# Transformer block: conditioned norms, causal attention, gated expert feed-forward

A Trainium2 kernel in raw Bass, and a series of changes to it. Each change is traced through the code, then its result is given.

`plan` turns the computation into one list, `steps`, and gives each step in `ACT_STAGES` or `VEC_STAGES` one or two of the seven banks of `ps`; every engine walks that same list and runs its own branches. The tensor engine fills banks, the scalar and vector engines drain them, and the semaphores `act_filled`, `act_drained`, `vec_filled` and `vec_drained` count those fills and drains by slot. Queries and keys lie in `q_stack` and `k_stack` as 112 rows of bf16 product pieces plus two rows that carry the softmax shift. For each of the ten items n, which are half the heads of one query block, `max_t` copies the shift into `max_row` and two DMAs move it to `q_stack`, counted on `max_in[n]`. The scalar engine drains `scores` into the `PROB_BUFS` slots of `probs`, gpsimd masks the diagonal tiles there, and `probs_v` follows.

## The inputs

The reference program's inputs, by name, type and shape:

~~~text
L0_attn_hidden_states: float32 [1, 2048, 128]
L0_attn_Wq: float32 [128, 128]
L0_attn_Wk: float32 [128, 128]
L0_attn_Wv: float32 [128, 128]
L0_ffn_gate_W: float32 [8, 128]
L0_ffn_expert_W: float32 [8, 128, 128]
L0_ffn_out_W: float32 [128, 128]
L0_c: float32 [1, 128]
L0_wmod: float32 [128, 768]
~~~

## The kernel

This version passes the check below. Parts that the changes do not touch are left out, as marked.

~~~python
from contextlib import ExitStack
import concourse.bass as bass
from concourse import mybir
F32 = mybir.dt.float32
BF16 = mybir.dt.bfloat16
ALU = mybir.AluOpType
ACT = mybir.ActivationFunctionType
AX = mybir.AxisListType
P = 128
S, D = 2048, 128
NH = 8
HD = D // NH
NE = 8
TOP_P = 0.3
EPS = 1e-5
GATE_FLOOR = 0.25
NT = S // P
TG = 4
GROUP = TG * P
NG = S // GROUP
HALF = 4
BLOCKS = [(0, 4), (4, 4), (8, 4), (12, 2), (14, 2)]
NB = len(BLOCKS)
GATE_STEPS = 6
NI = 2 * NB
VW = 32
PRODUCTS = [(0, 0), (0, 1), (0, 2), (1, 0), (1, 1), (1, 2), (2, 0)]
NPR = len(PRODUCTS)
ROWS = NPR * HD
SHIFT_ROWS = 2
SCORE_SCALE = HD ** -0.5
MASKED = -(2.0 ** 100)
BANKS = 7
PROB_BUFS = 4
PREPARED_AFTER = {2: 1, 3: 2}
WARM = (11, 1, 2, 8)
FILL_TO_TAKE = 250
TAKE_TO_FILL = 360
ROWS_TO_SCORES = 1500
STACKS_TO_MAXIMA = 1800
PROBS_V_PASSES = 500
KEEP_PAIR = 50
FIRST_ROWS_EARLY = 300
BIAS = (0, 0, 0, 0, 400, 0)
BACKLOG = {"act": 0.45, "vec": 0.15, "pool": 0, "sp": 0}
BANK = 512
ACT_STAGES = {"spread", "weights", "ffn_weights", "norm_t", "values", "max_t", "scores", "norm2_t"}
VEC_STAGES = {"modulation", "expert_out", "project", "maxima", "context_t", "logits", "ffn"}
PAIR_STAGES = {"modulation", "maxima", "ffn"}
def item_batches():
    return [(n, j) for n in range(NI) for j in range(sum(BLOCKS[n // 2]))]
def score_width(n, j):
    first, tiles = BLOCKS[n // 2]
    return (tiles - max(0, j - first)) * P
def maxima_width(n, i, c):
    return min(BANK, (BLOCKS[n // 2][0] + i + 1) * P - c * BANK)
def score_slots(n):
    return BLOCKS[n // 2][1]
def key_chunks(n):
    return BLOCKS[n // 2][0] // TG + 1
def maxima_units(n):
    return [("maxima", n, i, e, c) for i in range(BLOCKS[n // 2][1]) for e in range(HALF // 2)
            for c in range(key_chunks(n))]
def token_stats(name, k):
    return [("tile_stats", name, k), ("mean_var", name, k), (name, k)]
def stack_loads(g):
    return [("store", g)] + [("stack", g, r) for r in sorted(range(NPR), key=lambda r: 2 in PRODUCTS[r])]
def prepare(g):
    return (token_stats("stats", g) + [("normalize", g), ("norm_t", g), ("project", g, 1), ("project", g, 0),
                                       ("middle", g, 1), ("middle", g, 0)] + stack_loads(g) + [("values", g)])
def finish(k):
    return (token_stats("stats2", k) + [("normalize2", k), ("norm2_t", k), ("logits", k), ("gate_shift", k)]
            + [("gate", k, m) for m in range(GATE_STEPS)] + [("ffn", k)])
def estimate(s, batches):
    kind = s[0]
    if kind == "scores":
        n, j = batches[s[1]]
        w = score_width(n, j) * HALF // score_slots(n)
        mask = [("pool", 600)] if j >= BLOCKS[n // 2][0] and s[2] == score_slots(n) - 1 else []
        return w / 2.4 + 3, [("act", w / 1.2 + 51)] + mask, 200
    if kind == "maxima":
        w = maxima_width(s[1], s[2], s[4])
        return w / 1.2 + 6 + (110 if s[4] == key_chunks(s[1]) - 1 else 0), [("vec", 2 * w * 1.042 + 65)], 200
    if kind == "probs_v":
        return score_width(*batches[s[1]]) * 4 / 2.4 + 80, [], PROBS_V_PASSES
    if kind == "middle":
        return 0, [("act", 520), ("pool", 1113) if s[1] else ("vec", 600)], 200
    if kind == "warm":
        return 213 * s[1], [], 0
    pe, takers, passes = {
        "silu": (0, [("vec", 1100)], 200), "spread_zeros": (0, [("pool", 2300)], 0),
        "spread_rows": (0, [("pool", 4400)], 0),
        "constants": (0, [("pool", 6800)], 0),
        "weights": (330, [("act", 370)], 200), "ffn_weights": (110, [("act", 220)], 200),
        "modulation": (440, [("vec", 470)], 200), "expert_out": (430, [("vec", 340)], 200),
        "gates": (0, [("vec", 1300)], 200), "spread": (640, [("act", 480)], 200),
        "tile_stats": (0, [("vec", 800)], 100), "mean_var": (0, [("vec", 300)], 100),
        "stats": (0, [("vec", 150), ("pool", 1000)], 200), "stats2": (0, [("vec", 150), ("pool", 1000)], 200),
        "normalize": (0, [("act", 1600)], 200), "normalize2": (0, [("act", 1600)], 200),
        "norm_t": (430, [("act", 620)], 200), "norm2_t": (430, [("act", 620)], 200),
        "project": (855, [("act", 480), ("vec", 600)], 200),
        "values": (860, [("act", 480)], 200),
        "max_reduce": (0, [("vec", 100)], 100), "max_high": (0, [("vec", 80)], 100),
        "max_sum": (0, [("vec", 90)], 100), "context_add": (0, [("vec", 350)], 100),
        "max_t": (220, [("act", 680)], ROWS_TO_SCORES),
        "store": (0, [("sp", 1700)], 2400), "stack": (0, [("sp", 950)], 0), "context": (0, [("act", 480)], 200),
        "context_t": (430, [("vec", 650)], 200), "logits": (30, [("vec", 450)], 300),
        "gate_shift": (0, [("act", 200)], 200), "gate": (0, [("vec", 95)], 100),
        "ffn": (1720, [("vec", 2100)], 200)}[kind]
    if kind in ("context", "context_t", "context_add"):
        share = BLOCKS[s[1] // 2][1] / TG
    elif kind in ("tile_stats", "mean_var") and s[1] == "stats2":
        share = BLOCKS[s[2]][1] / TG
    elif kind in ("normalize2", "norm2_t", "ffn"):
        share = BLOCKS[s[1]][1] / TG
    else:
        share = 1
    return pe * share, [(engine, ns * share) for engine, ns in takers], passes
def plan():
    batches = item_batches()
    maxima = [maxima_units(n) for n in range(NI)]
    last_batch = {n: b for b, (n, _) in enumerate(batches)}
    fixed = [("warm", WARM[0]), ("spread_zeros",)] + token_stats("stats", 0)
    fixed += [("silu",), ("normalize", 0), ("weights",), ("modulation",), ("ffn_weights",), ("spread_rows",)]
    fixed += token_stats("stats", 1)
    fixed += [("gates",), ("warm", WARM[1]),
             ("norm_t", 0), ("warm", WARM[2]), ("project", 0, 1), ("project", 0, 0), ("constants",),
             ("middle", 0, 1), ("middle", 0, 0), ("normalize", 1), ("expert_out",), ("warm", WARM[3])]
    spreads = [("spread", h, qk) for h in range(NH) for qk in (1, 0)]
    by_pair = [[m for m in maxima[n] if m[3] == e] for n in range(2) for e in range(2)]
    fixed += spreads[0:4] + [("norm_t", 1)] + spreads[4:6]
    fixed += [("project", 1, 1), ("project", 1, 0), ("middle", 1, 1), ("middle", 1, 0)]
    for m, spread in zip(by_pair[0], spreads[6:8] + spreads[8:10]):
        fixed += [m, spread]
    fixed += stack_loads(1)[:1]
    for m, spread in zip(by_pair[1], spreads[10:12] + [("values", 0), ("values", 1)]):
        fixed += [m, spread]
    maxima_stream = by_pair[2] + spreads[12:16] + by_pair[3] + [m for n in range(2, NI) for m in maxima[n]]
    streams = [[], [(name, n) for n in range(NI) for name in ("max_reduce", "max_high", "max_sum", "max_t")],
               stack_loads(1)[1:] + prepare(2) + prepare(3), maxima_stream,
               [("probs_v", b) for b in range(len(batches))],
               [("scores", b, e) for b, (n, _) in enumerate(batches) for e in range(score_slots(n))]]
    before = {("tile_stats", "stats", g): ("max_sum", n) for g, n in PREPARED_AFTER.items()}
    for n in range(NI):
        before[("max_reduce", n)] = maxima[n][-1]
        before[("max_high", n)] = ("max_reduce", n)
        before[("max_sum", n)] = ("max_high", n)
        before[("max_t", n)] = ("max_sum", n)
        before[("context", n)] = ("probs_v", last_batch[n])
        before[("context_t", n)] = ("context", n)
# ... lines 151 to 156 left out
    order, banks, last_users = [], {}, {}
    done, now = {}, {"pe": 0.0, "act": 0.0, "vec": 0.0, "pool": 0.0, "sp": 0.0}
    empty = [0.0] * BANKS
    user = [None] * BANKS
    def ready(s):
        if s[0] == "scores":
            needs = [("max_t", batches[s[1]][0])] + ([("probs_v", s[1] - PROB_BUFS)] if s[1] >= PROB_BUFS else [])
        elif s[0] == "probs_v":
            n, j = batches[s[1]]
# ... lines 166 to 175 left out
        if s[0] == "stack":
            return max(done[needs[0]], now["sp"] - 500)
        late = STACKS_TO_MAXIMA if s[0] == "maxima" and chunk else 0
        return max([done[m] for m in needs] + [0.0]) + late
    def choose_banks(s):
        if s[0] in PAIR_STAGES:
            first = min(range(0, BANKS - 1, 2), key=lambda b: max(empty[b:b + 2]))
            return [first, first + 1]
        if s[0] in ACT_STAGES or s[0] in VEC_STAGES:
            def cost_of(b):
                at = max(empty[b], now["pe"])
                return at + (KEEP_PAIR if b < BANKS - 1 and empty[b ^ 1] <= now["pe"] else 0), empty[b]
            return [min(range(BANKS), key=cost_of)]
        return []
    def place(s, start, used):
# ... lines 191 to 194 left out
        for engine, ns in takers:
            hears = FILL_TO_TAKE if on_pe or engine in ("pool", "sp") else 0
            now[engine] = end = max(now[engine], end + hears) + ns
            if engine not in ("pool", "sp"):
                taken_out = end
        banks[s] = used
# ... lines 201 to 227 left out
def block_kernel(nc, x_in, wq_in, wk_in, wv_in, gate_w_in, expert_w_in, out_w_in, c_in, wmod_in, out):
    steps, banks_of, last_users = plan()
    batches = item_batches()
    last_batch = {n: b for b, (n, _) in enumerate(batches)}
    act_slot = {s: k for k, s in enumerate([s for s in steps if s[0] in ACT_STAGES])}
    vec_slot = {s: k for k, s in enumerate([s for s in steps if s[0] in VEC_STAGES])}
    diagonal = [b for b, (n, j) in enumerate(batches) if j >= BLOCKS[n // 2][0]]
    def first_query(b):
        n, j = batches[b]
        return max(0, j - BLOCKS[n // 2][0]) * P
    def masks_until(b):
        return sum(1 for d in diagonal if d <= b)
    with ExitStack() as ctx:
        def sb(name, shape, dt):
            return ctx.enter_context(nc.sbuf_tensor(name, shape, dt))
        def sem(name):
            return ctx.enter_context(nc.semaphore(name))
        ps = ctx.enter_context(nc.psum_tensor("ps", [P, BANKS, BANK], F32))
        ctx_ps = ctx.enter_context(nc.psum_tensor("ctx_ps", [P, BANK], F32))
# ... lines 247 to 280 left out
        left = sb("left", [P, 2, GROUP], F32)
        q_stack = sb("q_stack", [P, NH, S], BF16)
        k_stack = sb("k_stack", [P, NH, S], BF16)
        v_aug = sb("v_aug", [P, NT, NH, VW], F32)
        part_max = sb("part_max", [P, 2, TG, HALF, NG], F32)
        neg_max = sb("neg_max", [P, TG * HALF], F32)
        max_piece = sb("max_piece", [P, 2, TG, SHIFT_ROWS, HALF], BF16)
        max_row = sb("max_row", [SHIFT_ROWS * HALF, 2, GROUP], BF16)
        spread = sb("spread", [P, 2, 3, NH, NPR, HD], BF16)
        probs = sb("probs", [P, PROB_BUFS, HALF, GROUP], F32)
        ctx_t = sb("ctx_t", [P, 2, GROUP], F32)
        ctx_norm = sb("ctx_norm", [P, TG, HALF * HD], F32)
        sum_inv = sb("sum_inv", [P, TG, HALF], F32)
        h2_t = sb("h2_t", [P, GROUP], F32)
        top = sb("top", [P, TG], F32)
# ... lines 296 to 304 left out
        scratch = nc.dram_tensor("piece_scratch", (3, 2, D, S), BF16, kind="Internal").ap()
# ... lines 306 to 312 left out
        act_filled = sem("act_filled")
        act_drained = sem("act_drained")
        vec_filled = sem("vec_filled")
        vec_drained = sem("vec_drained")
# ... lines 317 to 330 left out
        max_ready = sem("max_ready")
        max_in = [sem(f"max_in{n}") for n in range(NI)]
        masked = sem("masked")
        pv_done = sem("pv_done")
# ... lines 335 to 337 left out
        CONSTS = dict(ident=2, ones=3, half_neg=4, spread=5 + 2 * NPR, ident_bf=7 + 2 * NPR,
# ... lines 339 to 343 left out
        def wait_normed(engine, k, tiles):
            before = sum(norm_tiles[m][1] for m in range(k) if by_vec_norm[m] == by_vec_norm[k])
            engine.wait_ge(vec_normed if by_vec_norm[k] else act_normed, before + tiles)
        x_tiles = x_in.rearrange("b (t p) d -> p (b t) d", p=P)
        out_tiles = out.rearrange("b (t p) d -> p (b t) d", p=P)
        block = ctx.enter_context(nc.Block())
        @block.sync
        def _(sp):
            for g in range(NG):
                sp.dma_start(x_sb[:, TG * g:TG * g + TG, :],
                             x_tiles[:, TG * g:TG * g + TG, :]).then_inc(x_in_sem[g], 16)
                if g == 0:
                    for k, w in ((2, wv_in), (3, out_w_in)):
                        sp.dma_start(w_sb[:, k, :], w).then_inc(w_in, 16)
                    sp.dma_start(gate_w[:, :], gate_w_in).then_inc(w_in, 16)
            sp.dma_start(expert_w[:, :, :], expert_w_in[0:2].rearrange("e h d -> h e d")).then_inc(expert_in, 16)
            sp.wait_ge(const_ready, CONSTS["ones_row"])
            sp.dma_start(k_stack[ROWS:ROWS + SHIFT_ROWS, :, :],
                         ones_row[:, :].unsqueeze(1).broadcast_to([SHIFT_ROWS, NH, S])).then_inc(ones_in, 16)
            for step in steps:
                if step[0] == "store":
                    g = step[1]
                    cols = slice(g * GROUP, (g + 1) * GROUP)
                    for k in range(3):
                        sp.wait_ge(piece_ready[k], 2 * g + 2)
                        sp.dma_start(scratch[k, :, :, cols].rearrange("a p c -> p a c"),
                                     piece[k][:, :, cols]).then_inc(stored[g] if k < 2 else stored_lo[g], 16)
                elif step[0] == "stack":
                    _, g, r = step
                    cols = slice(g * GROUP, (g + 1) * GROUP)
                    sp.wait_ge(stored[g], 32)
                    if 2 in PRODUCTS[r]:
                        sp.wait_ge(stored_lo[g], 16)
                    for qk, stack in enumerate((q_stack, k_stack)):
                        sp.dma_start(stack[r * HD:(r + 1) * HD, :, cols],
                                     scratch[PRODUCTS[r][qk], qk, :, cols].rearrange("(h p) c -> p h c", p=HD)
                                     ).then_inc(stack_in[g], 16)
                elif step[0] == "ffn":
                    first, tiles = BLOCKS[step[1]]
                    sp.wait_ge(vec_drained, vec_slot[step] + 1)
                    sp.dma_start(out_tiles[:, first:first + tiles, :],
                                 result[:, step[1] % 2, 0:tiles]).then_inc(out_stored[step[1]], 16)
            for k in range(NB):
                sp.wait_ge(out_stored[k], 16)
        @block.gpsimd
        def _(pool):
            pool.memset(ident[:, :], 0.0).then_inc(const_ready, 1)
            pool.wait_ge(const_ready, 1)
            pool.affine_select(out=ident[:, :], in_=ident[:, :], compare_op=ALU.not_equal, fill=1.0, base=0,
                               pattern=[[-1, P]], channel_multiplier=1).then_inc(const_ready, 1)
            pool.memset(ones[:, :], 1.0).then_inc(const_ready, 1)
            pool.memset(half_neg[:, :], -0.5).then_inc(const_ready, 1)
            for step in steps:
                if step[0] in ("stats", "stats2"):
                    k = norm_no[step]
                    if k == 0:
                        pool.wait_ge(const_ready, CONSTS["half_neg"])
                    pool.wait_ge(var_ready, k + 1)
                    if k >= 2:
                        wait_normed(pool, k - 2, norm_tiles[k - 2][1])
                    tiles = norm_tiles[k][1]
                    pool.tensor_tensor(rstd[:, k % 2, 0:tiles], var_eps[:, k % 2, 0:tiles], half_neg[:, 0:tiles],
                                       ALU.pow).then_inc(rstd_ready if by_vec_norm[k] else pool_order, 1)
                    if by_vec_norm[k]:
                        continue
                    pool.wait_ge(pool_order, k + 1 - sum(by_vec_norm[:k]))
                    pool.tensor_tensor(norm_shift[:, k % 2, 0:tiles], neg_mean[:, k % 2, 0:tiles],
                                       rstd[:, k % 2, 0:tiles], ALU.mult).then_inc(rstd_ready, 1)
                elif step[0] == "spread_zeros":
                    pool.memset(spread[:, :, :, :, :, :].rearrange("p a k h r d -> p (a k h r d)").bitcast(F32),
                                0.0).then_inc(const_ready, 1)
# ... lines 415 to 441 left out
                elif step[0] == "scores" and step[1] in diagonal and step[2] == score_slots(batches[step[1]][0]) - 1:
                    b = step[1]
                    q0 = first_query(b)
                    part = probs[:, b % PROB_BUFS, :, q0:q0 + P]
                    pool.wait_ge(act_drained, act_slot[step] + 1)
                    pool.affine_select(out=part, in_=part, compare_op=ALU.is_ge, fill=0.0, base=0,
                                       pattern=[[0, HALF], [1, P]], channel_multiplier=-1).then_inc(masked, 1)
        @block.scalar
        def _(act):
            def drained(instruction):
                instruction.then_inc(act_drained, 1)
            act.dma_start(c_col[:, :], c_in.rearrange("a d -> d a")).then_inc(c_loaded, 16)
            act.dma_start(wmod[:, :, :], wmod_in.rearrange("d (s n) -> d s n", s=6)).then_inc(mod_in, 16)
# ... lines 455 to 458 left out
            for step in steps:
                if step in act_slot:
                    k = act_slot[step]
                    bank = ps[:, banks_of[step][0], :]
                    act.wait_ge(act_filled, k + 1)
                if step[0] == "scores":
                    _, b, e = step
                    n = batches[b][0]
                    q0, tiles = first_query(b), BLOCKS[n // 2][1]
                    heads = HALF // score_slots(n)
                    if b >= PROB_BUFS:
                        act.wait_ge(pv_done, b - PROB_BUFS + 1)
# ... lines 471 to 473 left out
                elif step[0] == "spread":
                    _, h, qk = step
                    drained(act.copy((q_stack, k_stack)[qk][0:ROWS, h, 0:GROUP], bank[0:ROWS, :]))
                elif step[0] == "weights":
                    drained(act.copy(w_t[:, :, :], bank[:, 0:3 * D].rearrange("p (w n) -> p w n", w=3)))
# ... lines 479 to 481 left out
                elif step[0] in ("normalize", "normalize2") and not by_vec_norm[norm_no[("stats" + step[0][9:], step[1])]]:
                    k = norm_no[("stats" + step[0][9:], step[1])]
                    if k >= 2:
                        name, h = norms[k - 2]
                        act.wait_ge(act_filled, act_slot[("norm" + name[5:] + "_t", h)] + 1)
                    act.wait_ge(rstd_ready, k + 1)
                    first, tiles = norm_tiles[k]
                    for t in range(tiles):
                        act.activation(normed[:, k % 2, t, :], x_sb[:, first + t, :], ACT.Identity,
                                       scale=rstd[:, k % 2, t:t + 1],
                                       bias=norm_shift[:, k % 2, t:t + 1]).then_inc(act_normed, 1)
                elif step[0] == "middle":
                    _, g, qk = step
                    act.wait_ge(vec_drained, vec_slot[("project", g, qk)] + 1)
                    act.copy(piece[1][:, qk, g * GROUP:(g + 1) * GROUP], left[:, qk, :]).then_inc(piece_ready[1], 1)
                elif step[0] == "norm_t":
                    g = step[1]
                    act.wait_ge(vec_drained, vec_slot[("modulation",)] + 1)
                    drained(act.activation(h_t[:, g * GROUP:(g + 1) * GROUP], bank, ACT.Identity,
                                           scale=mod_col[:, 2:3], bias=mod_col[:, 0:1]))
                elif step[0] == "project":
                    _, g, qk = step
                    act.wait_ge(vec_filled, vec_slot[step] + 1)
                    act.copy(piece[0][:, qk, g * GROUP:(g + 1) * GROUP],
                             ps[:, banks_of[step][0], :]).then_inc(piece_ready[0], 1)
                elif step[0] == "values":
                    g = step[1]
                    act.wait_ge(const_ready, CONSTS["v_one"])
                    drained(act.copy(v_aug[:, TG * g:TG * g + TG, :, 0:HD],
                                     bank.rearrange("p (t h d) -> p t h d", t=TG, h=NH)))
                elif step[0] == "max_t":
                    n = step[1]
                    if n >= 2:
                        act.wait_ge(max_in[n - 2], 16 * SHIFT_ROWS)
                    (tile, tiles), first = BLOCKS[n // 2], HALF * (n % 2)
                    rows = bank.bitcast(BF16)[0:SHIFT_ROWS * HALF, 0:tiles * P]
                    drained(act.copy(max_row[:, n % 2, 0:tiles * P], rows))
                    act.wait_ge(act_drained, act_slot[step] + 1)
                    for a in range(SHIFT_ROWS):
                        act.dma_start(q_stack[ROWS + a:ROWS + a + 1, first:first + HALF, tile * P:(tile + tiles) * P],
                                      max_row[HALF * a:HALF * (a + 1), n % 2, 0:tiles * P]).then_inc(max_in[n], 16)
                elif step[0] == "context":
                    n = step[1]
                    act.wait_ge(pv_done, last_batch[n] + 1)
                    if n >= 2:
                        act.wait_ge(vec_filled, vec_slot[("context_t", n - 2)] + 1)
                    queries = BLOCKS[n // 2][1] * P
                    act.copy(ctx_t[:, n % 2, 0:queries], ctx_ps[:, 0:queries]).then_inc(ctx_copied, 1)
                elif step[0] == "norm2_t":
                    g = step[1]
                    if g:
                        act.wait_ge(vec_filled, vec_slot[("ffn", g - 1)] + 1)
                    queries = BLOCKS[g][1] * P
                    drained(act.activation(h2_t[:, 0:queries], bank[:, 0:queries], ACT.Identity,
                                           scale=mod_col[:, 3:4], bias=mod_col[:, 1:2]))
                elif step[0] == "gate_shift":
                    g = step[1]
                    act.wait_ge(vec_drained, vec_slot[("logits", g)] + 1)
                    tiles = BLOCKS[g][1]
                    act.activation(gate_e[:, 0:tiles, :], shifted[:, 0:tiles, :], ACT.Exp).then_inc(gate_exp, 1)
        @block.vector
        def _(dve):
            chain = [0]
            made = {}
            def make(step, instruction):
                chain[0] += 1
                instruction.then_inc(vec_order, 1)
                made[step] = chain[0]
            def link(instruction):
                chain[0] += 1
                instruction.then_inc(vec_order, 1)
                dve.wait_ge(vec_order, chain[0])
            dve.memset(zeros[:, :], 0.0).then_inc(zeros_ready, 1)
            for step in steps:
# ... lines 556 to 564 left out
                elif step[0] == "tile_stats":
                    k = norm_no[step[1:]]
                    first, tiles = norm_tiles[k]
                    if step[1] == "stats":
                        dve.wait_ge(x_in_sem[step[2]], 16)
                    else:
                        dve.wait_ge(vec_order, made[("context_add", 2 * step[2] + 1)])
                    for t in range(tiles):
                        instruction = dve.bn_stats(bn[:, k % 2, t, :], x_sb[:, first + t, :])
                    make(step, instruction)
                elif step[0] == "mean_var":
# ... lines 576 to 589 left out
                elif step[0] in ("normalize", "normalize2") and by_vec_norm[norm_no[("stats" + step[0][9:], step[1])]]:
                    k = norm_no[("stats" + step[0][9:], step[1])]
                    if k >= 2:
                        name, h = norms[k - 2]
                        dve.wait_ge(act_filled, act_slot[("norm" + name[5:] + "_t", h)] + 1)
                    dve.wait_ge(rstd_ready, k + 1)
                    first, tiles = norm_tiles[k]
                    for t in range(tiles):
                        dve.tensor_scalar(normed[:, k % 2, t, :], x_sb[:, first + t, :], mean_var[:, k % 2, t, 0:1],
                                          rstd[:, k % 2, t:t + 1], ALU.subtract, ALU.mult).then_inc(vec_normed, 1)
                elif step[0] == "silu":
# ... lines 601 to 610 left out
                elif step[0] == "gates":
# ... lines 612 to 616 left out
                    link(dve.scalar_tensor_tensor(gates[:, :, :], gate_size[:, :, :], GATE_FLOOR, gate_sign[:, :, :],
                                                  ALU.max, ALU.mult))
                    dve.wait_ge(act_drained, act_slot[("weights",)] + 1)
                    dve.tensor_tensor(wv_gated[:, :], w_t[:, 2, :], gates[:, 0, :],
                                      ALU.mult).then_inc(gates_ready, 1)
# ... lines 622 to 636 left out
                elif step[0] == "max_reduce":
                    n = step[1]
                    tiles = BLOCKS[n // 2][1]
                    dve.wait_ge(vec_drained, vec_slot[maxima_units(n)[-1]] + 1)
                    make(step, dve.tensor_reduce(neg_max[:, 0:tiles * HALF],
                                                 part_max[:, n % 2, 0:tiles, :, 0:key_chunks(n)].rearrange(
                                                     "p i e c -> p (i e) c"), AX.X, ALU.max, negate=True))
                elif step[0] in ("max_high", "max_sum"):
                    n = step[1]
                    tiles = BLOCKS[n // 2][1]
                    whole = neg_max[:, 0:tiles * HALF].rearrange("p (i e) -> p i e", e=HALF)
                    pieces = max_piece[:, n % 2, 0:tiles]
                    if step[0] == "max_high":
                        dve.wait_ge(vec_order, made[("max_reduce", n)])
                        if n >= 2:
                            dve.wait_ge(act_filled, act_slot[("max_t", n - 2)] + 1)
                        make(step, dve.tensor_copy(pieces[:, :, 0, :], whole))
                    else:
# ... lines 655 to 657 left out
                elif step[0] == "context_t":
                    n = step[1]
                    tiles = BLOCKS[n // 2][1]
                    heads = banks[:, 0, 0:tiles * P].rearrange("p (t h v) -> p t h v", t=tiles, h=HALF)
                    link(dve.reciprocal(sum_inv[:, 0:tiles, :], heads[:, :, :, HD]))
                    dve.tensor_tensor(ctx_norm[:, 0:tiles, :].rearrange("p t (h d) -> p t h d", h=HALF),
                                      heads[:, :, :, 0:HD],
                                      sum_inv[:, 0:tiles, :].unsqueeze(3).broadcast_to([P, tiles, HALF, HD]),
                                      ALU.mult).then_inc(vec_drained, 1)
                elif step[0] == "context_add":
                    n = step[1]
                    (first, tiles), feature = BLOCKS[n // 2], (n % 2) * HALF * HD
                    dve.wait_ge(vec_drained, vec_slot[("context_t", n)] + 1)
                    part = x_sb[:, first:first + tiles, feature:feature + HALF * HD]
                    make(step, dve.tensor_tensor(part, part, ctx_norm[:, 0:tiles, :], ALU.add))
                elif step[0] == "logits":
# ... lines 674 to 705 left out
                elif step[0] == "ffn":
                    g = step[1]
                    first, tiles = BLOCKS[g]
                    dve.wait_ge(vec_order, made[("gate", g, GATE_STEPS - 1)])
                    if g >= 2:
                        dve.wait_ge(out_stored[g - 2], 16)
                    flat = banks.rearrange("p b (t e d) -> p (b t) e d", t=TG // 2, e=2)
                    for t in range(tiles):
                        instruction = dve.scalar_tensor_tensor(
                            result[:, g % 2, t, :], flat[:, t, 0, :], expert_scale[:, t, 0:1], x_sb[:, first + t, :],
                            ALU.mult, ALU.add)
                    link(instruction)
# ... lines 718 to 727 left out
        def _(pe):
            def wait_spread(h):
                pe.wait_ge(act_drained, act_slot[("spread", h, 0)] + 1)
            for step in steps:
                if step in act_slot:
# ... lines 733 to 739 left out
                if by_act:
                    pe.wait_ge(act_drained, max(by_act))
                if by_vec:
                    pe.wait_ge(vec_drained, max(by_vec))
                last = None
                if step[0] == "scores":
# ... lines 746 to 749 left out
                    if j == 0 and e == 0:
                        pe.wait_ge(max_in[n], 16 * SHIFT_ROWS)
                        if n == 0:
                            pe.wait_ge(ones_in, 16)
# ... lines 754 to 779 left out
                elif step[0] == "probs_v":
# ... lines 781 to 783 left out
                    q0, queries = first_query(b), tiles * P
                    pe.wait_ge(act_drained, act_slot[("scores", b, score_slots(n) - 1)] + 1)
                    if b in diagonal:
                        pe.wait_ge(masked, masks_until(b))
                    if j % TG == 0 and j // TG == first // TG:
                        pe.wait_ge(act_drained, act_slot[("values", j // TG)] + 1)
                    if j == 0 and n:
                        pe.wait_ge(ctx_copied, n)
# ... lines 792 to 823 left out
                elif step[0] == "expert_out":
                    pe.wait_ge(expert_in, 16)
                    pe.wait_ge(act_drained, act_slot[("ffn_weights",)] + 1)
                    for m in range(2):
                        last = pe.matmul(banks[:, 0, m * D:(m + 1) * D], expert_w[:, m, :], out_w_t[:, :],
# ... lines 829 to 834 left out
                elif step[0] == "project":
                    _, g, qk = step
                    pe.wait_ge(act_drained, act_slot[("norm_t", g)] + 1)
                    last = pe.matmul(banks[:, 0, :], w_t[:, qk, :], h_t[:, g * GROUP:(g + 1) * GROUP],
                                     start=True, stop=True)
# ... lines 840 to 858 left out
                elif step[0] == "logits":
                    g = step[1]
                    pe.wait_ge(act_drained, act_slot[("norm2_t", g)] + 1)
                    for t in range(BLOCKS[g][1]):
                        last = pe.matmul(banks[:, 0, t * NE:(t + 1) * NE], h2_t[:, t * P:(t + 1) * P], gate_w_t[:, :],
# ... lines 864 to 872 left out
_INS = ["L0_attn_hidden_states", "L0_attn_Wq", "L0_attn_Wk", "L0_attn_Wv", "L0_ffn_gate_W", "L0_ffn_expert_W",
        "L0_ffn_out_W", "L0_c", "L0_wmod"]
def kernel(**inputs):
# ... lines 876 to 880 left out
    for name in _INS:
        a = np.ascontiguousarray(inputs[name])
        arrays[f"in_{name}"] = a
        args.append(nc.dram_tensor(f"in_{name}", a.shape, mybir.dt.from_np(a.dtype), kind="ExternalInput").ap())
    out = nc.dram_tensor("out_x", (1, S, D), F32, kind="ExternalOutput").ap()
# ... lines 886 to 889 left out
~~~

## The check

Each version is built for the chip and then run in the instruction-level simulator with its race detector on. The run must end, and the outputs must be finite and agree with the reference within bounds. A version can fail by a data race (a PSUM bank conflict among them), a semaphore race, a deadlock, NaN or inf, wrong values, a read of memory that it has not written, or a refusal by the build. The simulator fills memory that was never written with NaN and refuses most reads of bytes that still belong to an earlier tile.

## Change 1, to the kernel above

~~~diff
--- before.py
+++ after.py
@@ -102,7 +102,7 @@
         "values": (860, [("act", 480)], 200),
         "max_reduce": (0, [("vec", 100)], 100), "max_high": (0, [("vec", 80)], 100),
         "max_sum": (0, [("vec", 90)], 100), "context_add": (0, [("vec", 350)], 100),
-        "max_t": (220, [("act", 680)], ROWS_TO_SCORES),
+        "max_t": (220, [("act", 480), ("sp", 1200)], ROWS_TO_SCORES),
         "store": (0, [("sp", 1700)], 2400), "stack": (0, [("sp", 950)], 0), "context": (0, [("act", 480)], 200),
         "context_t": (430, [("vec", 650)], 200), "logits": (30, [("vec", 450)], 300),
         "gate_shift": (0, [("act", 200)], 200), "gate": (0, [("vec", 95)], 100),
@@ -378,6 +378,13 @@
                         sp.dma_start(stack[r * HD:(r + 1) * HD, :, cols],
                                      scratch[PRODUCTS[r][qk], qk, :, cols].rearrange("(h p) c -> p h c", p=HD)
                                      ).then_inc(stack_in[g], 16)
+                elif step[0] == "max_t":
+                    n = step[1]
+                    (tile, tiles), first = BLOCKS[n // 2], HALF * (n % 2)
+                    sp.wait_ge(act_drained, act_slot[step] + 1)
+                    for a in range(SHIFT_ROWS):
+                        sp.dma_start(q_stack[ROWS + a:ROWS + a + 1, first:first + HALF, tile * P:(tile + tiles) * P],
+                                     max_row[HALF * a:HALF * (a + 1), n % 2, 0:tiles * P]).then_inc(max_in[n], 16)
                 elif step[0] == "ffn":
                     first, tiles = BLOCKS[step[1]]
                     sp.wait_ge(vec_drained, vec_slot[step] + 1)
@@ -513,13 +520,9 @@
                     n = step[1]
                     if n >= 2:
                         act.wait_ge(max_in[n - 2], 16 * SHIFT_ROWS)
-                    (tile, tiles), first = BLOCKS[n // 2], HALF * (n % 2)
+                    tiles = BLOCKS[n // 2][1]
                     rows = bank.bitcast(BF16)[0:SHIFT_ROWS * HALF, 0:tiles * P]
                     drained(act.copy(max_row[:, n % 2, 0:tiles * P], rows))
-                    act.wait_ge(act_drained, act_slot[step] + 1)
-                    for a in range(SHIFT_ROWS):
-                        act.dma_start(q_stack[ROWS + a:ROWS + a + 1, first:first + HALF, tile * P:(tile + tiles) * P],
-                                      max_row[HALF * a:HALF * (a + 1), n % 2, 0:tiles * P]).then_inc(max_in[n], 16)
                 elif step[0] == "context":
                     n = step[1]
                     act.wait_ge(pv_done, last_batch[n] + 1)
~~~

The change moves the `max_t` DMAs from `max_row` into `q_stack` from the scalar engine's queue to the sync engine's, and edits the `max_t` entry of `estimate` to match. Two things are to be checked: whether every wait ahead of `max_t` in the sync queue can be met without that step's `max_in[n]`, and whether `max_row` is rewritten only after the DMAs reading it have completed.

Ahead of `max_t` n the sync queue holds its opening loads, a wait on `const_ready`, which gpsimd raises, earlier `max_t` steps, and `store`, `stack` and `ffn` steps. `store` waits for `piece_ready[k]` at 2g + 2, fed by `project` and `middle`, which `prepare`, or `fixed` for g = 1, lists before it. `stack` waits for the sync queue's own stores, and `ffn` waits for `vec_slot[step] + 1`, a count of steps up to itself. In `ready`, `scores` needs `("max_t", batches[s[1]][0])`, so the tensor wait on `max_in[n]` stands after `max_t` n in `steps`. The scalar wait on it stands in `max_t` n + 2, later in the same stream. Nothing ahead of `max_t` n depends on `max_in[n]`.

`max_row` has two slots, chosen by `n % 2`. Sync issues its two DMAs after `act_drained` reports the copy, and each adds 16 to a semaphore used by that n alone, 32 in all. The scalar engine next writes the slot at n + 2, behind `act.wait_ge(max_in[n - 2], 16 * SHIFT_ROWS)`. That is the full 32, so both reads have finished before the rewrite.

Verdict: it passes the check.

Result: the version passed the check.

## Change 2, on top of change 1

~~~diff
--- before.py
+++ after.py
@@ -102,7 +102,7 @@
         "values": (860, [("act", 480)], 200),
         "max_reduce": (0, [("vec", 100)], 100), "max_high": (0, [("vec", 80)], 100),
         "max_sum": (0, [("vec", 90)], 100), "context_add": (0, [("vec", 350)], 100),
-        "max_t": (220, [("act", 480), ("sp", 1200)], ROWS_TO_SCORES),
+        "max_t": (220, [("act", 680)], ROWS_TO_SCORES),
         "store": (0, [("sp", 1700)], 2400), "stack": (0, [("sp", 950)], 0), "context": (0, [("act", 480)], 200),
         "context_t": (430, [("vec", 650)], 200), "logits": (30, [("vec", 450)], 300),
         "gate_shift": (0, [("act", 200)], 200), "gate": (0, [("vec", 95)], 100),
~~~

The change sets the `max_t` entry of `estimate` back to 680 ns of the scalar engine and no sync time, while the sync engine still issues the DMAs. Two things are to be checked: whether the step order from `plan` leaves no engine waiting in a cycle through `max_in[n]`, and whether the waits on `act_drained` and `vec_drained` protect each bank of `ps` under that plan.

`estimate` feeds times to `plan`; what must precede what is set elsewhere. In `ready`, `scores` needs `("max_t", batches[s[1]][0])`, looked up as `done[m]`, and one stream lists `max_t` for n = 0 to 9. So `max_t` n stands in `steps` before both waits on `max_in[n]`, the tensor one in `scores` and the scalar one in `max_t` n + 2. Sync posts it at `max_t` n after `act_drained` reaches `act_slot[step] + 1`, a count of steps up to that one. Each link through `max_in[n]` points backwards in the one list all engines walk, so no cycle closes.

`act_slot` and `vec_slot` number the same `steps` that come with `banks_of` and `last_users`. Before a fill the tensor engine waits for `max(by_act)` on `act_drained` and `max(by_vec)` on `vec_drained`. For `max_t` the increment sits on the copy that reads the bank; the DMAs read `max_row`. The Trainium skill's page "PSUM — Partial Sum Buffer" states that ScalarE and VectorE queues are strict FIFO, so a count covers its slot and all earlier ones.

Verdict: it passes the check.

Result: the version passed the check.

## Change 3, on top of change 2

~~~diff
--- before.py
+++ after.py
@@ -520,9 +520,13 @@
                     n = step[1]
                     if n >= 2:
                         act.wait_ge(max_in[n - 2], 16 * SHIFT_ROWS)
-                    tiles = BLOCKS[n // 2][1]
+                    (tile, tiles), first = BLOCKS[n // 2], HALF * (n % 2)
                     rows = bank.bitcast(BF16)[0:SHIFT_ROWS * HALF, 0:tiles * P]
                     drained(act.copy(max_row[:, n % 2, 0:tiles * P], rows))
+                    act.wait_ge(act_drained, act_slot[step] + 1)
+                    for a in range(SHIFT_ROWS):
+                        act.dma_start(q_stack[ROWS + a:ROWS + a + 1, first:first + HALF, tile * P:(tile + tiles) * P],
+                                      max_row[HALF * a:HALF * (a + 1), n % 2, 0:tiles * P]).then_inc(max_in[n], 16)
                 elif step[0] == "context":
                     n = step[1]
                     act.wait_ge(pv_done, last_batch[n] + 1)
~~~

The change gives the scalar engine's `max_t` branch a wait and DMAs from `max_row` into `q_stack`, while the sync engine's `max_t` branch stays as it is. Two things are to be checked: whether a wait for `16 * SHIFT_ROWS` on `max_in[n]` covers every DMA that increments it, and whether all writes to the same rows of `q_stack` are ordered against each other.

For one n the sync branch issues two DMAs and the scalar branch two more, each with `.then_inc(max_in[n], 16)`. That makes 64 counts against waits for `16 * SHIFT_ROWS` = 32. Both access patterns have 4 as slowest dimension above 1, so by the Trainium skill's page "DMA: Bandwidth & Descriptors" each DMA runs on four engines and the sequencer posts the other 12 at once. Four DMAs can post 48 before any data lands, so the wait does not cover them.

At n = 0 both branches write `q_stack` rows 112 and 113, heads 0 to 3, columns 0 to 511. Each side waits for `act_drained` at `act_slot[step] + 1`, and neither waits for the other's DMA. Nothing orders the two queues, so the two writes of row 112 form a data race. They carry the same bytes, so this overlap alone would leave the right values; the short count could do harm, by letting `scores` read early. The overlap is met first: both queues issue after the same copy, and readers wait for counts these DMAs post.

Verdict: it fails with a data race.

Result: the version failed with a data race.

~~~text
RaceCondition: Single-core race (core 0)
WRITE(q_stack) without proper synchronization with prior op WRITE(q_stack) that updates max_in0 to 16, but this WRITE only waited on max_in0 >= 0. Both are SDMA packets (numbered per (queue, engine) ring, over the whole run, in the order their producers registered them): prior is packets on HWDGE queue of SP (qSPDynamicHW) engines 0,1,2,3 (#18 on engine 0); current is packets on HWDGE queue of Activation (qActDynamicHW) engines 0,1,2,3 (#4 on engine 0): different DMA queues, and nothing but a waited semaphore orders packets across queues. Remedy: wait the earlier DMA's semaphore before issuing [cut]
[cut]
~~~

## Change 4, to the kernel above

~~~diff
--- before.py
+++ after.py
@@ -102,7 +102,7 @@
         "values": (860, [("act", 480)], 200),
         "max_reduce": (0, [("vec", 100)], 100), "max_high": (0, [("vec", 80)], 100),
         "max_sum": (0, [("vec", 90)], 100), "context_add": (0, [("vec", 350)], 100),
-        "max_t": (220, [("act", 680)], ROWS_TO_SCORES),
+        "max_t": (220, [("act", 480), ("sp", 1200)], ROWS_TO_SCORES),
         "store": (0, [("sp", 1700)], 2400), "stack": (0, [("sp", 950)], 0), "context": (0, [("act", 480)], 200),
         "context_t": (430, [("vec", 650)], 200), "logits": (30, [("vec", 450)], 300),
         "gate_shift": (0, [("act", 200)], 200), "gate": (0, [("vec", 95)], 100),
~~~

The change has `estimate` charge `max_t` 480 ns of the scalar engine and 1200 ns of the sync engine, while the scalar engine still issues its DMAs. Two things are to be checked: whether the step order that `plan` returns lets every engine's waits be met, and whether each bank of `ps` is refilled only after its last user in that plan has drained it.

The scalar branch still waits for 32 on `max_in[n - 2]`, copies into `max_row` and issues both DMAs itself, behind its own `act_drained` count. Sync has no `max_t` branch; the 1200 ns enter `now["sp"]`, which `ready` uses for `stack` as `now["sp"] - 500`. Times move steps, but precedence comes from `needs` and the streams: `scores` needs its `max_t`, `max_t` n - 2 is listed before `max_t` n, and `stack_loads` puts `store` before every `stack`. So `max_in[n]` is posted by an earlier step than either wait on it, and the sync wait for 32 on `stored[g]` is fed by its own earlier DMAs.

`place` sets `taken_out = end` only for engines outside `("pool", "sp")`, so a `max_t` bank is guessed free after 480 ns of scalar time instead of 680. A low guess costs only waiting: before filling, the tensor engine waits for `max(by_act)` and `max(by_vec)`, slots numbered over these `steps`. The scalar queue is strict FIFO by the Trainium skill's page "PSUM — Partial Sum Buffer", so the count proves the copy has read the bank.

Verdict: it passes the check.

Result: the version passed the check.
